# A change to a kernel

A Trainium2 kernel in raw Bass. Each change is traced through the code before it is run; then its result is given, and at the end why.

## The kernel

This version passes the check below. Parts that the changes do not touch are left out, as marked.

~~~python
import concourse.bass as bass
from concourse import mybir
from contextlib import ExitStack
def kernel_body(
    nc, x_in, ctx_t, mask_in, wq_in, wkv_in, wout_in, bout_in, wr_in, ebias_in,
    wg_in, wu_in, wd_in, ws_in, w_in, wvec_in, b_in, wcw_in, bcw_in, wcb_in, bcb_in,
    fg_in, fu_in, fd_in, out,
):
    fp32 = mybir.dt.float32
    bf16 = mybir.dt.bfloat16
    i32 = mybir.dt.int32
    ALU = mybir.AluOpType
    ACT = mybir.ActivationFunctionType
    AX = mybir.AxisListType
    ds = bass.ds
    B, S, D = x_in.shape
    C = ctx_t.shape[2]
    P = 128
    KD = D // P
    INNER = wq_in.shape[1]
    DH = 64
    H = INNER // DH
    HC = INNER // P
    NJ = (C + S - 1) // S
    JR = [min(S, C - j * S) for j in range(NJ)]
    JF = C // S
    E = wr_in.shape[1]
    F = wg_in.shape[1] // (E + 1)
    FT = F * (E + 1)
    FC = (FT + P - 1) // P
    TB = 4
    N4 = TB * S
    NT = B // TB
    G = 512
    FI = fg_in.shape[1]
    FIC = FI // P
    HALF = 4
    UNIT = 2 * HALF
    NU = (C + UNIT - 1) // UNIT
    CP = NU * UNIT
    NEG = -1e30
    ROUND = 12582912.0
    EPS = 1e-5
    NP = B // 2
    ctx = ExitStack()
    with ctx:
        def sb(name, shape, dt=fp32):
            return ctx.enter_context(nc.sbuf_tensor(name, shape, dt))
        def sem(name):
            return ctx.enter_context(nc.semaphore(name))
# ... lines 51 to 57 left out
        half = sb("half", [S, B])
# ... lines 59 to 70 left out
        big = sb("big", [P, 12800])
        qT = big[:, :].rearrange("p (c n) -> p c n", c=HC)
        wg = big[:, 0:KD * FT].rearrange("p (k n) -> p k n", k=KD)
        wu = big[:, KD * FT:2 * KD * FT].rearrange("p (k n) -> p k n", k=KD)
        wd = big[:, 2 * KD * FT:2 * KD * FT + FC * D].rearrange("p (c n) -> p c n", c=FC)
        HW = KD * HALF * S
        zt = [big[:, HW * m:HW * (m + 1)].rearrange("p (k t f) -> p k t f", k=KD, t=HALF) for m in range(2)]
        ht = [big[:, HW * (2 + m):HW * (3 + m)].rearrange("p (k t f) -> p k t f", k=KD, t=HALF) for m in range(2)]
        txtT = [big[:, 6400 + KD * CP * m:6400 + KD * CP * (m + 1)].rearrange("p (k t) -> p k t", k=KD) for m in range(2)]
        o = 6400 + 2 * KD * CP
        cwb = [big[0:S, o + 2 * C * m:o + 2 * C * (m + 1)].rearrange("p (w t) -> p w t", w=2) for m in range(2)]
        o += 4 * C
        assert o <= 12800
        work = sb("work", [P, FC * N4])
# ... lines 85 to 92 left out
        hqT = work[:, 4608:4608 + FIC * S // 2].bitcast(bf16).rearrange("p (c n) -> p c n", c=FIC)
        rho = work[0:S, 0:3 * C].rearrange("p (a t) -> p a t", a=3)
        ee = work[0:S, 3 * C:4 * C]
        o = 4 * C
        raw = work[0:S, o:o + 2 * (UNIT + CP)].rearrange("p (a t) -> p a t", a=2)
        sim = sb("sim", [S, B, NJ, H])
        smax = sb("smax", [S, B, H])
        ssum = sb("ssum", [S, B, H])
# ... lines 101 to 109 left out
        wx = sb("wx", [P, KD, D])
        bcol = sb("bcol", [P, KD])
        wvec = sb("wvec", [P, KD])
        lrow = sb("lrow", [P, HALF * S])
        pairsel = sb("pairsel", [P, 2])
        wc = sb("wc", [P, 2, KD])
        wcrep = sb("wcrep", [P, 2, KD, S])
        bc = sb("bc", [S, 2])
        featT = sb("featT", [P, KD, B * S])
        mrow = sb("mrow", [B, CP], i32)
# ... lines 120 to 124 left out
        rowf = sb("rowf", [1, 3, B])
        table = sb("table", [1, 2, B], i32)
        maskb = sb("maskb", [S, 2, C], i32)
        sm = sb("sm", [S, 8])
        xq = sb("xq", [P, KD, B * S], bf16)
        fq = sb("fq", [P, 3, 2048], bf16)
        fsc = sb("fsc", [P, 4, 3])
# ... lines 132 to 135 left out
        psum = ctx.enter_context(nc.psum_tensor("psum", [P, 8, G], fp32))
        bank = [psum[:, i, :] for i in range(8)]
        s = {}
        for name in (
            "ld_x0 ld_x1 ld_x2 ld_x3 ld_misc ld_wq ld_wkv ld_wout ld_moe ld_ff ld_ctx0 ld_ctx1 ld_mrow ld_mask0 ld_mask1 st_out ident_rdy "
            "sim_zero const p_chain q_ready q_ev qT_ev k_mm prod_rdy sim_mm sim_tp st_ev sim_ev s_chain max_sub exp_done p_rdy "
            "v_mm v_used pv_done tp_done tp_ev o_mm x1_rdy bo_rdy "
            "r_mm sig_done r_chain gw_rdy g_mm silu_done h_rdy d_mm d_used x2_chain "
            "f_mm f_ev tab_chain tab_rdy t_mm t_ev cw_mm cw_ev rho_zero z_rdy t_done rho_mm rho_tp row_ev raw_ev "
            "a_chain e_in e_done w_in w_done x3_rdy "
            "fw_mean fw_bc fw_chain fw_rdy fg_mm fu_mm fs_done fh_chain hq_rdy hT_mm hT_ev fo_mm x4_rdy h_used "
            "c_in c_done ctx_x cnt_mm cnt_in d8 al_rdy").split():
# ... lines 148 to 150 left out
        def sum_of(b, par, u, hf):
            return (zt[hf], featT[:, :, ds(b * S, S)].unsqueeze(2).broadcast_to([P, KD, HALF, S]),
                    txtT[par][:, :, ds(u * UNIT + hf * HALF, HALF)].unsqueeze(3).broadcast_to([P, KD, HALF, S]))
        def row(t, b):
            return t[:, ds(b, 1), :].rearrange("p a d -> p (a d)")
        def chain(eng, sm_, base=0):
            n = [0]
            def link(ins):
                n[0] += 1
                ins.then_inc(sm_, 1)
                eng.wait_ge(sm_, base + n[0])
            return link
        def ln_stats(dve, n, b):
            dve.bn_stats(row(stats, b), row(x, b)).then_inc(lns[n]["ch"], 1)
        def ln_vector(dve, n):
            q = lns[n]
            if n == 0:
                for b in range(B):
                    if b % 4 == 0:
                        dve.wait_ge(s[f"ld_x{b // 4}"], 16)
                    ln_stats(dve, n, b)
            for b in range(B):
                dve.wait_ge(q["ch"], b + 1)
                dve.bn_aggr(meanvar[:, b, :], stats[:, b, :]).then_inc(q["stat"], 1)
            dve.wait_ge(q["stat"], B)
            dve.wait_ge(q["rstd"], 1)
            if n == 3:
                with dve.Fori(0, B) as b:
                    dve.tensor_scalar(row(xl, b), row(x, b),
                                      meanvar[:, ds(b, 1), 0:1].rearrange("p a s -> p (a s)"), rstd[:, ds(b, 1)],
                                      ALU.subtract, ALU.mult).then_inc(q["ch"], 1)
                dve.wait_ge(q["ch"], 2 * B)
                link = chain(dve, q["ch"], 2 * B)
                link(dve.tensor_reduce(amax[:, 0, :], xl[:, :, :], AX.X, ALU.max, apply_absolute_value=True))
                link(dve.tensor_scalar(amax[:, 1, :], amax[:, 0, :], 1e-5, None, ALU.max))
                link(dve.reciprocal(amax[:, 2, :], amax[:, 1, :]))
                link(dve.tensor_scalar(amax[:, 2, :], amax[:, 2, :], 127.0, None, ALU.mult))
                link(dve.tensor_scalar(amax[:, 1, :], amax[:, 1, :], 1.0 / 127.0, None, ALU.mult))
                with dve.Fori(0, NP) as i:
                    for par in range(2):
                        b = 2 * i + par
                        xb = row(xl, b)
                        base = 2 * B + 5 + 4 * i + 2 * par
                        dve.tensor_scalar(xb, xb, amax[:, 2, ds(b, 1)], 127.0, ALU.mult, ALU.min).then_inc(q["ch"], 1)
                        dve.wait_ge(q["ch"], base + 1)
                        dve.tensor_scalar(xb, xb, -128.0, ROUND, ALU.max, ALU.add).then_inc(q["ch"], 1)
                        dve.wait_ge(q["ch"], base + 2)
                        dve.wait_ge(q["T"], b + 1)
                        dve.tensor_scalar(lnN[:, par, :], xb, ROUND, None, ALU.subtract).then_inc(q["x"], 1)
            else:
                with dve.Fori(0, NP) as i:
                    for par in range(2):
                        b = 2 * i + par
                        dve.wait_ge(q["T"], b + 1)
                        dve.tensor_scalar(lnN[:, par, :], row(x, b),
                                          meanvar[:, ds(b, 1), 0:1].rearrange("p a s -> p (a s)"), rstd[:, ds(b, 1)],
                                          ALU.subtract, ALU.mult).then_inc(q["x"], 1)
# ... lines 208 to 213 left out
        def ln_tensor(pe, n):
            q = lns[n]
            pe.sem_inc(q["T"], 2)
            with pe.Fori(0, NP) as i:
                for par in range(2):
                    b = 2 * i + par
                    pe.wait_ge(q["x"], b + 1)
                    pe.wait_ge(q["ev"], b + 1)
                    for k in range(KD):
                        last = pe.transpose(bank[6 + par][:, k * S:(k + 1) * S],
                                            lnN[:, par, k * P:(k + 1) * P], ident[0:S, 0:S])
                    last.then_inc(q["T"], 1)
        def ln_scalar(act, n):
            q = lns[n]
            dst = xq if n == 3 else lnT
            act.sem_inc(q["ev"], 2)
            with act.Fori(0, NP) as i:
                for par in range(2):
                    b = 2 * i + par
                    act.wait_ge(q["T"], b + 3)
                    act.activation(dst[:, :, ds(b * S, S)],
                                   bank[6 + par][:, 0:KD * S].rearrange("p (k s) -> p k s", k=KD),
                                   ACT.Copy).then_inc(q["ev"], 1)
        def ln_done(eng, n):
            eng.wait_ge(lns[n]["ev"], B + 2)
        @block.sync
        def _(sp):
            for g in range(0, B, 4):
                sp.dma_start(x[:, g:g + 4, :], x_in[g:g + 4].rearrange("b s d -> s b d")).then_inc(s[f"ld_x{g // 4}"], 16)
            sp.dma_start(wq, wq_in.rearrange("(k p) n -> p k n", p=P)).then_inc(s["ld_wq"], 16)
            sp.dma_start(wkv, wkv_in.rearrange("(k p) n -> p k n", p=P)).then_inc(s["ld_wkv"], 16)
            def load_ctx(b, par, used, count):
                if used is not None:
                    sp.wait_ge(used, count)
                sp.dma_start(ctxb[:, par, :, :], ctx_t[ds(b, 1), :, :].rearrange("a (k p) c -> p (a k) c", p=P)
                             ).then_inc(s[f"ld_ctx{par}"], 16)
            load_ctx(0, 0, None, 0)
            load_ctx(1, 1, None, 0)
            sp.dma_start(wout[:, :, :], wout_in.rearrange("(c p) n -> p c n", p=P)).then_inc(s["ld_wout"], 16)
            with sp.Fori(1, NP) as i:
                for par in range(2):
                    load_ctx(2 * i + par, par, s["k_mm"], HC // 2 * (2 * i + par - 1))
            sp.wait_ge(s["k_mm"], HC // 2 * B)
            load_ctx(0, 0, None, 0)
            load_ctx(1, 1, None, 0)
            sp.wait_ge(s["prod_rdy"], B * (HC // 2) + 2)
            sp.dma_start(wg, wg_in.rearrange("(k p) n -> p k n", p=P)).then_inc(s["ld_moe"], 16)
            sp.dma_start(wu, wu_in.rearrange("(k p) n -> p k n", p=P)).then_inc(s["ld_moe"], 16)
            with sp.Fori(1, NP) as i:
                for par in range(2):
                    load_ctx(2 * i + par, par, s["v_mm"], NJ * (2 * i + par - 1))
            full = FT // P
            sp.dma_start(wd[:, 0:full, :], wd_in[0:full * P].rearrange("(c p) n -> p c n", p=P)).then_inc(s["ld_moe"], 16)
            sp.dma_start(wd[0:FT - full * P, full, :], wd_in[full * P:FT, :]).then_inc(s["ld_moe"], 16)
            sp.wait_ge(s["v_mm"], NJ * B)
            def load_mask(b, par):
                sp.dma_start(maskb[:, par, :], mask_in[ds(b, 1), :].broadcast_to([S, C])
                             ).then_inc(s[f"ld_mask{par}"], 16)
            for par in range(2):
                load_ctx(par, par, None, 0)
                load_mask(par, par)
            sp.dma_start(fw[0].rearrange("p (k n) -> p k n", k=KD), fg_in.rearrange("(k p) n -> p k n", p=P)).then_inc(s["ld_ff"], 16)
            sp.dma_start(fw[1].rearrange("p (k n) -> p k n", k=KD), fu_in.rearrange("(k p) n -> p k n", p=P)).then_inc(s["ld_ff"], 16)
            sp.dma_start(fw[2].rearrange("p (k n) -> p k n", k=FIC), fd_in.rearrange("(k p) n -> p k n", p=P)).then_inc(s["ld_ff"], 16)
            with sp.Fori(1, NP) as i:
                for par in range(2):
                    b = 2 * i + par
                    load_ctx(b, par, s["ctx_x"], b - 1)
                    sp.wait_ge(s["e_in"], b - 1)
                    load_mask(b, par)
            with sp.Fori(0, NP) as i:
                sp.wait_ge(s["x4_rdy"], 2 * i + 4)
                sp.dma_start(out[ds(2 * i, 2)].rearrange("b s d -> s b d"), x[:, ds(2 * i, 2), :]).then_inc(s["st_out"], 16)
            sp.wait_ge(s["st_out"], 16 * NP)
        @block.gpsimd
        def _(pool):
            link = chain(pool, s["p_chain"])
            link(pool.memset(ident[:, :], 0.0))
            pool.affine_select(out=ident[:, :], in_=ident[:, :], compare_op=ALU.not_equal, fill=1.0,
                               base=0, pattern=[[-1, P]], channel_multiplier=1).then_inc(s["ident_rdy"], 1)
            pool.wait_ge(s["ident_rdy"], 1)
            link(pool.memset(half[:, :], -0.5))
            link(pool.memset(ones[:, :], 1.0))
            link(pool.memset(pairsel[:, :], 0.0))
            for n in range(4):
                link(pool.memset(pairsel[32 * n:32 * n + 1, n // 2:n // 2 + 1], 1.0))
            link(pool.memset(headsel[:, :, :], 0.0))
            link(pool.memset(headsel[0:DH, 0, 0:1], 1.0))
            link(pool.memset(headsel[0:DH, 1, 2:3], 1.0))
            link(pool.memset(headsel[DH:P, 1, 3:4], 1.0))
            link(pool.memset(mrow[:, C:CP], 0))
            link(pool.iota(kdowni[:, :], pattern=[[-1, NU]], base=NU, channel_multiplier=0))
            link(pool.iota(down8i[:, :], pattern=[[-1, E]], base=E, channel_multiplier=0))
            pool.memset(headsel[DH:P, 0, 1:2], 1.0).then_inc(s["const"], 1)
            pool.dma_start(mrow[:, 0:C], mask_in).then_inc(s["ld_mrow"], 16)
            small = [(wr[:, :, :], wr_in.rearrange("(k p) n -> p k n", p=P)),
                     (ebias[:, :], ebias_in.rearrange("(a n) -> a n", a=1).broadcast_to([S, E])),
                     (bout[:, :], bout_in.rearrange("(a n) -> a n", a=1).broadcast_to([S, D])),
                     (wsx[:, :, :], ws_in.rearrange("(k p) n -> p k n", p=P)),
                     (wx[:, :, :], w_in.rearrange("(k p) n -> p k n", p=P)),
                     (bc[:, 0:1], bcw_in.rearrange("(a n) -> a n", a=1).broadcast_to([S, 1])),
                     (bc[:, 1:2], bcb_in.rearrange("(a n) -> a n", a=1).broadcast_to([S, 1]))]
            for dst, src in small:
                pool.dma_start(dst, src).then_inc(s["ld_misc"], 16)
            with nc.allow_non_contiguous_dma(reason="256 values each, once"):
                for dst, src in ((bcol[:, :], b_in.rearrange("a (k p) -> p (a k)", p=P)),
                                 (wvec[:, :], wvec_in.rearrange("(k p) a -> p (k a)", p=P)),
                                 (wc[:, 0, :], wcw_in.rearrange("a (k p) -> p (a k)", p=P)),
                                 (wc[:, 1, :], wcb_in.rearrange("a (k p) -> p (a k)", p=P))):
                    pool.dma_start(dst, src).then_inc(s["ld_misc"], 16)
            pool.wait_ge(s["const"], 1)
            ln_gpsimd(pool, 0)
            pool.wait_ge(s["ld_misc"], 16 * 11)
            pool.wait_ge(lns[0]["x"], B)
            pool.tensor_tensor(x[:, :, :], x[:, :, :], bout[:, :].unsqueeze(1).broadcast_to([S, B, D]), ALU.add
                               ).then_inc(s["bo_rdy"], 1)
            pool.sem_inc(s["pv_done"], 2)
            with pool.Fori(0, NP) as i:
                for par in range(2):
                    b = 2 * i + par
                    for j in range(1, NJ):
                        n = JR[j]
                        pool.wait_ge(s["v_used"], NJ * b + j + 3)
                        if j > 1:
                            pool.wait_ge(s["pv_done"], (NJ - 1) * b + j + 1)
                        pool.tensor_tensor(pacc[par][0:n, :], pacc[par][0:n, :], ptmp[(par * (NJ - 1) + j - 1) % 2][0:n, :],
                                           ALU.add).then_inc(s["pv_done"], 1)
            ln_gpsimd(pool, 1)
            ln_gpsimd(pool, 2)
            ln_gpsimd(pool, 3)
        @block.tensor
        def _(pe):
# ... lines 346 to 380 left out
            pe.sem_inc(s["sim_mm"], 2)
# ... lines 382 to 486 left out
            def project_ctx(b, par, i):
                pe.wait_ge(s[f"ld_ctx{par}"], 2 * 16 * (B // 2) + 16 * i + 16)
                pe.wait_ge(s["t_ev"], b + 1)
                for m in range(KD):
                    for k in range(KD):
                        last = pe.matmul(bank[m][:, 0:C], wsx[:, k, m * P:(m + 1) * P], ctxb[:, par, k, :],
                                         start=(k == 0), stop=(k == KD - 1))
                last.then_inc(s["t_mm"], 1)
                pe.wait_ge(s["cw_ev"], b + 1)
                for m in range(2):
                    for k in range(KD):
                        last = pe.matmul(bank[2 + m][0:S, 0:C], wcrep[:, m, k, :], ctxb[:, par, k, :],
                                         start=(k == 0), stop=(k == KD - 1))
                last.then_inc(s["ctx_x"], 1)
            def turn_logits(unit, b):
                pe.wait_ge(s["row_ev"], unit + b + 1)
                pe.wait_ge(s["raw_ev"], unit + b)
                for t in range(HALF):
                    last = pe.matmul(bank[6][0:S, 2 * t:2 * t + 2], lrow[:, t * S:(t + 1) * S], pairsel[:, :],
                                     start=True, stop=True)
                last.then_inc(s["rho_tp"], 1)
            def logits(b):
                first = pe.value_load(table[0:1, 0, ds(b, 1)], min_val=0, max_val=NU - 1)
                ends = pe.value_load(table[0:1, 1, ds(b, 1)], min_val=1, max_val=B * NU)
                with pe.Fori(first, NU) as u:
                    for hf in range(2):
                        q = 2 * (ends + u) + hf
                        pe.wait_ge(s["t_done"], q + 3)
                        if hf == 0:
                            pe.wait_ge(s["row_ev"], ends + u + b + 1)
                        for k in range(KD):
                            n = 32 * (KD * hf + k)
                            last = pe.matmul(bank[4][n:n + 1, 0:HALF * S], wvec[:, k:k + 1],
                                             ht[hf][:, k, :, :], start=True, stop=True)
                        last.then_inc(s["rho_mm"], 1)
                        if hf == 0:
                            turn_logits(ends + u, b)
                turn_logits(ends + NU, b)
            pe.wait_ge(s["fw_mean"], 3)
            pe.matmul(bank[7][:, 0:3], ones[:, :], fsc[:, 0, :], start=True, stop=True).then_inc(s["fw_bc"], 1)
            pe.wait_ge(s["tab_rdy"], 1)
            pe.wait_ge(s["rho_zero"], 1)
            pe.wait_ge(s["c_done"], 1)
            pe.sem_inc(s["rho_tp"], NU)
            pe.sem_inc(s["rho_mm"], 2 * NU + 2)
            project_ctx(0, 0, 0)
            with pe.Fori(0, NP - 1) as i:
                for par in range(2):
                    b = 2 * i + par
                    project_ctx(b + 1, 1 - par, i + par)
                    logits(b)
            project_ctx(B - 1, 1, NP - 1)
            logits(B - 2)
            logits(B - 1)
            pe.wait_ge(s["x3_rdy"], B + 2)
            ln_tensor(pe, 3)
            ln_done(pe, 3)
# ... lines 544 to 555 left out
            def down(b, par):
                pe.wait_ge(s["hq_rdy"], b + 1)
                pe.wait_ge(s["hT_ev"], b + 1)
                for c in range(FIC):
                    last = pe.transpose(bank[4].bitcast(bf16)[:, c * S:(c + 1) * S],
                                        hq[:, c * P:(c + 1) * P], ident16[0:S, 0:S])
                last.then_inc(s["hT_mm"], 1)
                pe.wait_ge(s["hT_ev"], b + 2)
                pe.wait_ge(s["x4_rdy"], b + 1)
                for c in range(FIC):
                    last = pe.matmul(bank[6 + par][0:S, 0:D], hqT[:, c, :], fq[:, 2, c * D:(c + 1) * D],
                                     start=(c == 0), stop=(c == FIC - 1))
                last.then_inc(s["fo_mm"], 1)
# ... lines 569 to 575 left out
            down(B - 1, 1)
        @block.scalar
        def _(act):
            ln_scalar(act, 0)
            act.sem_inc(s["q_ev"], 2)
            with act.Fori(0, NT) as t:
                for c in range(HC):
# ... lines 583 to 585 left out
            act.sem_inc(s["st_ev"], 2)
# ... lines 587 to 603 left out
            act.wait_ge(s["r_mm"], 1)
            act.activation(rt[:, 0, :, :], bank[7][0:S, 0:B * E].rearrange("p (b e) -> p b e", b=B), ACT.Sigmoid
                           ).then_inc(s["sig_done"], 1)
            with act.Fori(0, NT) as t:
                for c in range(FC):
                    w = min(P, FT - c * P)
                    act.wait_ge(s["g_mm"], t * FC + c + 1)
# ... lines 611 to 613 left out
            act.sem_inc(s["f_ev"], 2)
            act.sem_inc(s["t_ev"], 1)
            act.sem_inc(s["cw_ev"], 1)
            for name in ("row_ev", "raw_ev"):
                act.sem_inc(s[name], NU)
            act.sem_inc(s["t_done"], 2 * NU + 2)
            act.wait_ge(s["ld_misc"], 16 * 11)
            with act.Fori(0, NT) as t:
                for m in range(KD):
                    act.wait_ge(s["f_mm"], t * KD + m + 1)
                    act.activation(featT[:, m, ds(t * N4, N4)], bank[m][:, 0:N4], ACT.Identity, bias=bcol[:, m:m + 1]
                                   ).then_inc(s["f_ev"], 1)
            def copy_ctx(b, par):
                act.wait_ge(s["t_mm"], b + 1)
                act.activation(txtT[par][:, :, 0:C], psum[:, 0:KD, 0:C], ACT.Copy).then_inc(s["t_ev"], 1)
                act.wait_ge(s["ctx_x"], b + 1)
                act.wait_ge(s["x3_rdy"], b + 1)
                act.activation(cwb[par], psum[0:S, 2:4, 0:C], ACT.Copy).then_inc(s["cw_ev"], 1)
            def copy_rows():
                act.activation(lrow[:, :], bank[4][:, 0:HALF * S], ACT.Copy).then_inc(s["row_ev"], 1)
            def copy_turned(col, par):
                act.activation(raw[:, par, ds(col, UNIT)].rearrange("p (h t) -> p t h", h=2),
                               bank[6][0:S, 0:UNIT].rearrange("p (t h) -> p t h", t=HALF),
                               ACT.Copy).then_inc(s["raw_ev"], 1)
            def tanhs(b, par):
                first = act.value_load(table[0:1, 0, ds(b, 1)], min_val=0, max_val=NU - 1)
                ends = act.value_load(table[0:1, 1, ds(b, 1)], min_val=1, max_val=B * NU)
                with act.Fori(first, NU) as u:
                    for hf in range(2):
                        q = 2 * (ends + u) + hf
                        act.wait_ge(s["z_rdy"], q + 3)
                        act.wait_ge(s["rho_mm"], q + 1)
                        act.activation(ht[hf], zt[hf], ACT.Tanh).then_inc(s["t_done"], 1)
                        if hf == 0:
                            act.wait_ge(s["rho_mm"], q + 2)
                            act.wait_ge(s["rho_tp"], ends + u + b)
                            copy_rows()
                    turned = act.to_reg(ends + u + b + 1)
                    act.wait_ge(s["tab_rdy"], 1)
                    act.wait_ge(s["rho_tp"], turned)
                    copy_turned(u * UNIT, par)
                act.wait_ge(s["rho_mm"], 2 * ends + 2 * NU + 2)
                act.wait_ge(s["rho_tp"], ends + NU + b)
                copy_rows()
                act.wait_ge(s["rho_tp"], ends + NU + b + 1)
                copy_turned(NU * UNIT, par)
            def weigh(b):
                act.wait_ge(s["e_in"], b + 1)
                act.activation(ee[:, :], rho[:, 1, :], ACT.Exp, bias=sm[:, 0:1], accum_out=sm[:, 1:2]
                               ).then_inc(s["e_done"], 1)
                act.wait_ge(s["w_in"], b + 1)
                for m in range(2):
                    last = act.activation(sm[:, 5 + m:6 + m], sm[:, 2 + m:3 + m], ACT.Tanh,
                                          bias=bc[:, m:m + 1], scale=sm[:, 4:5])
                last.then_inc(s["w_done"], 1)
            act.wait_ge(s["rho_zero"], 1)
            copy_ctx(0, 0)
            copy_ctx(1, 1)
            tanhs(0, 0)
            with act.Fori(0, NP - 1) as i:
                for d in (1, 2):
                    b = 2 * i + d
                    tanhs(b, d % 2)
                    weigh(b - 1)
                    copy_ctx(b + 1, (d + 1) % 2)
            tanhs(B - 1, 1)
            weigh(B - 2)
            weigh(B - 1)
            ln_scalar(act, 3)
            act.wait_ge(s["al_rdy"], 2)
            act.sem_inc(s["fs_done"], 2)
# ... lines 685 to 707 left out
        def _(dve):
# ... lines 709 to 725 left out
            dve.tensor_copy(table[:, 1, :], rowf[:, 1, :]).then_inc(s["tab_rdy"], 1)
            dve.wait_ge(s["ld_misc"], 16 * 11)
            dve.tensor_copy(wcrep[:, :, :, :], wc[:, :, :].unsqueeze(3).broadcast_to([P, 2, KD, S])
                            ).then_inc(s["c_done"], 1)
            dve.memset(sim[:, :, NJ - 1, :], NEG).then_inc(s["s_chain"], 1)
            dve.wait_ge(s["s_chain"], 1)
            for n in (4, 5):
                dve.memset(bank[n][:, 0:C], 0.0).then_inc(s["sim_zero"], 1)
            dve.sem_inc(s["prod_rdy"], 2)
            dve.sem_inc(s["sim_ev"], 1)
# ... lines 736 to 809 left out
            def each(t):
                return t.unsqueeze(2).broadcast_to([S, B, E])
# ... lines 812 to 862 left out
                qlink(dve.tensor_scalar(fw[m], fw[m], fsc[:, 2, m:m + 1], 1.0, ALU.mult, ALU.min))
                qlink(dve.tensor_scalar(fw[m], fw[m], -1.0, ROUND, ALU.max, ALU.add))
                qlink(dve.tensor_scalar(fq[:, m, :], fw[m], ROUND, None, ALU.subtract))
            for par in range(2):
                link(dve.memset(txtT[par][:, :, C:CP], 0.0))
                link(dve.memset(raw[:, par, :], 0.0))
            link(dve.memset(bank[6][0:S, 0:UNIT], 0.0))
            dve.memset(bank[4][:, 0:HALF * S], 0.0).then_inc(s["rho_zero"], 1)
            dve.sem_inc(s["x3_rdy"], 2)
            dve.sem_inc(s["z_rdy"], 2 * NU + 2)
            dve.wait_ge(s["f_ev"], NT * KD + 2)
            def sums(b, par):
                first = dve.value_load(table[0:1, 0, ds(b, 1)], min_val=0, max_val=NU - 1)
                ends = dve.value_load(table[0:1, 1, ds(b, 1)], min_val=1, max_val=B * NU)
                this = dve.to_reg(b + 2)
                dve.wait_ge(s["tab_rdy"], 1)
                dve.wait_ge(s["t_ev"], this)
                with dve.Fori(first, NU) as u:
                    for hf in range(2):
                        q = 2 * (ends + u) + hf
                        dve.wait_ge(s["t_done"], q + 1)
                        dve.tensor_tensor(*sum_of(b, par, u, hf), ALU.add).then_inc(s["z_rdy"], 1)
            NS = 6
            def attend(b, par, i):
                ends = dve.value_load(table[0:1, 1, ds(b, 1)], min_val=1, max_val=B * NU)
                link = chain(dve, s["a_chain"], NS * b)
                dve.wait_ge(s["raw_ev"], ends + NU + b + 1)
                dve.wait_ge(s[f"ld_mask{par}"], 16 * i + 16)
                link(dve.tensor_scalar(rho[:, 0, :], maskb[:, par, :], -1.0, 1.0, ALU.mult, ALU.add))
                link(dve.scalar_tensor_tensor(rho[:, 1, :], rho[:, 0, :], NEG, raw[:, par, UNIT:UNIT + C],
                                              ALU.mult, ALU.add))
                dve.tensor_reduce(sm[:, 0:1], rho[:, 1, :], AX.X, ALU.max, negate=True).then_inc(s["e_in"], 1)
                dve.wait_ge(s["e_in"], b + 1)
                dve.wait_ge(s["e_done"], b + 1)
                dve.wait_ge(s["cw_ev"], b + 2)
                for m in range(2):
                    link(dve.tensor_tensor_reduce(out=rho[:, 2, :], in0=ee[:, :], in1=cwb[par][:, m, :], scale=1.0,
                                                  scalar=0.0, op0=ALU.mult, op1=ALU.add, accum_out=sm[:, 2 + m:3 + m]))
                dve.reciprocal(sm[:, 4:5], sm[:, 1:2]).then_inc(s["w_in"], 1)
                link(dve.tensor_scalar(lnN[:, 0, :], row(x, b), meanvar[:, ds(b, 1), 0], rstd[:, ds(b, 1)],
                                       ALU.subtract, ALU.mult))
                dve.wait_ge(s["w_done"], b + 1)
                link(dve.tensor_scalar(lnN[:, 0, :], lnN[:, 0, :], sm[:, 5:6], sm[:, 6:7], ALU.mult, ALU.add))
                dve.tensor_tensor(row(x, b), row(x, b), lnN[:, 0, :], ALU.add).then_inc(s["x3_rdy"], 1)
                dve.wait_ge(s["x3_rdy"], b + 3)
                ln_stats(dve, 3, b)
            sums(0, 0)
            with dve.Fori(0, NP - 1) as i:
                for d in (1, 2):
                    sums(2 * i + d, d % 2)
                    attend(2 * i + d - 1, (d + 1) % 2, i)
            sums(B - 1, 1)
            attend(B - 2, 0, NP - 1)
            attend(B - 1, 1, NP - 1)
            dve.wait_ge(s["x3_rdy"], B + 2)
            ln_vector(dve, 3)
            for m in range(2):
# ... lines 920 to 923 left out
            NH = 7
# ... lines 925 to 942 left out
            def residual4(b, par):
                dve.wait_ge(s["fo_mm"], b + 2)
                dve.scalar_tensor_tensor(row(x, b), bank[6 + par][0:S, 0:D], hm[:, par, 2:3], row(x, b),
                                         ALU.mult, ALU.add).then_inc(s["x4_rdy"], 1)
# ... lines 947 to 954 left out
def kernel(**inputs):
# ... lines 956 to 960 left out
    def experts(routed, shared):
        e, d, f = routed.shape
        return _np.concatenate([routed.transpose(1, 0, 2).reshape(d, e * f), shared], axis=1)
# ... lines 964 to 978 left out
    for name, a in laid.items():
        a = _np.ascontiguousarray(a)
        arrays[f"in_{name}_dram"] = a
        args.append(nc.dram_tensor(f"in_{name}_dram", a.shape, _mybir.dt.from_np(a.dtype), kind="ExternalInput").ap())
    shape, dtype = v["x"].shape, v["x"].dtype
    args.append(nc.dram_tensor("out_0_dram", shape, _mybir.dt.from_np(dtype), kind="ExternalOutput").ap())
# ... lines 985 to 988 left out
~~~

## The check

Each version is built for the chip and then run in the instruction-level simulator with its race detector on. The run must end, and the outputs must be finite and agree with the reference within bounds. A version can fail by a data race, a semaphore race, a deadlock, NaN or inf, wrong values, a read of memory that it has not written, or a refusal by the build. The simulator fills memory that was never written with NaN and refuses most reads of bytes that still belong to an earlier tile.

## Change 1, to the kernel above

~~~diff
--- before.py
+++ after.py
@@ -35,9 +35,11 @@
     FI = fg_in.shape[1]
     FIC = FI // P
     HALF = 4
-    UNIT = 2 * HALF
+    HALVES = 4
+    UNIT = HALVES * HALF
     NU = (C + UNIT - 1) // UNIT
     CP = NU * UNIT
+    PAD = CP - C
     NEG = -1e30
     ROUND = 12582912.0
     EPS = 1e-5
@@ -74,8 +76,8 @@
         wu = big[:, KD * FT:2 * KD * FT].rearrange("p (k n) -> p k n", k=KD)
         wd = big[:, 2 * KD * FT:2 * KD * FT + FC * D].rearrange("p (c n) -> p c n", c=FC)
         HW = KD * HALF * S
-        zt = [big[:, HW * m:HW * (m + 1)].rearrange("p (k t f) -> p k t f", k=KD, t=HALF) for m in range(2)]
-        ht = [big[:, HW * (2 + m):HW * (3 + m)].rearrange("p (k t f) -> p k t f", k=KD, t=HALF) for m in range(2)]
+        zt = [big[:, HW * m:HW * (m + 1)].rearrange("p (k t f) -> p k t f", k=KD, t=HALF) for m in range(HALVES)]
+        ht = [big[:, HW * m:HW * (m + 1)].rearrange("p (k t f) -> p k t f", k=KD, t=HALF) for m in range(HALVES, 2 * HALVES)]
         txtT = [big[:, 6400 + KD * CP * m:6400 + KD * CP * (m + 1)].rearrange("p (k t) -> p k t", k=KD) for m in range(2)]
         o = 6400 + 2 * KD * CP
         cwb = [big[0:S, o + 2 * C * m:o + 2 * C * (m + 1)].rearrange("p (w t) -> p w t", w=2) for m in range(2)]
@@ -93,8 +95,7 @@
         hqT = work[:, 4608:4608 + FIC * S // 2].bitcast(bf16).rearrange("p (c n) -> p c n", c=FIC)
         rho = work[0:S, 0:3 * C].rearrange("p (a t) -> p a t", a=3)
         ee = work[0:S, 3 * C:4 * C]
-        o = 4 * C
-        raw = work[0:S, o:o + 2 * (UNIT + CP)].rearrange("p (a t) -> p a t", a=2)
+        lrow = work[:, 4 * C:4 * C + HALF * S]
         sim = sb("sim", [S, B, NJ, H])
         smax = sb("smax", [S, B, H])
         ssum = sb("ssum", [S, B, H])
@@ -110,8 +111,8 @@
         wx = sb("wx", [P, KD, D])
         bcol = sb("bcol", [P, KD])
         wvec = sb("wvec", [P, KD])
-        lrow = sb("lrow", [P, HALF * S])
-        pairsel = sb("pairsel", [P, 2])
+        wpair = sb("wpair", [P, KD, 3])
+        rowsel = sb("rowsel", [P, HALVES])
         wc = sb("wc", [P, 2, KD])
         wcrep = sb("wcrep", [P, 2, KD, S])
         bc = sb("bc", [S, 2])
@@ -125,7 +126,7 @@
         rowf = sb("rowf", [1, 3, B])
         table = sb("table", [1, 2, B], i32)
         maskb = sb("maskb", [S, 2, C], i32)
-        sm = sb("sm", [S, 8])
+        sm = sb("sm", [S, 9])
         xq = sb("xq", [P, KD, B * S], bf16)
         fq = sb("fq", [P, 3, 2048], bf16)
         fsc = sb("fsc", [P, 4, 3])
@@ -138,10 +139,10 @@
         s = {}
         for name in (
             "ld_x0 ld_x1 ld_x2 ld_x3 ld_misc ld_wq ld_wkv ld_wout ld_moe ld_ff ld_ctx0 ld_ctx1 ld_mrow ld_mask0 ld_mask1 st_out ident_rdy "
-            "sim_zero const p_chain q_ready q_ev qT_ev k_mm prod_rdy sim_mm sim_tp st_ev sim_ev s_chain max_sub exp_done p_rdy "
+            "sim_zero act_set wp_rdy const p_chain q_ready q_ev qT_ev k_mm prod_rdy sim_mm sim_tp st_ev sim_ev s_chain max_sub exp_done p_rdy "
             "v_mm v_used pv_done tp_done tp_ev o_mm x1_rdy bo_rdy "
             "r_mm sig_done r_chain gw_rdy g_mm silu_done h_rdy d_mm d_used x2_chain "
-            "f_mm f_ev tab_chain tab_rdy t_mm t_ev cw_mm cw_ev rho_zero z_rdy t_done rho_mm rho_tp row_ev raw_ev "
+            "f_mm f_ev tab_chain tab_rdy t_mm t_ev cw_mm cw_ev rho_zero z_rdy t_done rho_mm rho_tp row_ev "
             "a_chain e_in e_done w_in w_done x3_rdy "
             "fw_mean fw_bc fw_chain fw_rdy fg_mm fu_mm fs_done fh_chain hq_rdy hT_mm hT_ev fo_mm x4_rdy h_used "
             "c_in c_done ctx_x cnt_mm cnt_in d8 al_rdy").split():
@@ -279,7 +280,7 @@
                 for par in range(2):
                     b = 2 * i + par
                     load_ctx(b, par, s["ctx_x"], b - 1)
-                    sp.wait_ge(s["e_in"], b - 1)
+                    sp.wait_ge(s["e_in"], b + 1)
                     load_mask(b, par)
             with sp.Fori(0, NP) as i:
                 sp.wait_ge(s["x4_rdy"], 2 * i + 4)
@@ -294,18 +295,20 @@
             pool.wait_ge(s["ident_rdy"], 1)
             link(pool.memset(half[:, :], -0.5))
             link(pool.memset(ones[:, :], 1.0))
-            link(pool.memset(pairsel[:, :], 0.0))
+            link(pool.memset(rowsel[:, :], 0.0))
             for n in range(4):
-                link(pool.memset(pairsel[32 * n:32 * n + 1, n // 2:n // 2 + 1], 1.0))
+                link(pool.affine_select(out=rowsel[32 * n:32 * n + 2, n // 2::2], in_=rowsel[32 * n:32 * n + 2, n // 2::2],
+                                        compare_op=ALU.not_equal, fill=1.0, base=0, pattern=[[-1, 2]],
+                                        channel_multiplier=1))
             link(pool.memset(headsel[:, :, :], 0.0))
             link(pool.memset(headsel[0:DH, 0, 0:1], 1.0))
             link(pool.memset(headsel[0:DH, 1, 2:3], 1.0))
             link(pool.memset(headsel[DH:P, 1, 3:4], 1.0))
-            link(pool.memset(mrow[:, C:CP], 0))
+            link(pool.memset(mrow[:, 0:PAD], 0))
             link(pool.iota(kdowni[:, :], pattern=[[-1, NU]], base=NU, channel_multiplier=0))
             link(pool.iota(down8i[:, :], pattern=[[-1, E]], base=E, channel_multiplier=0))
             pool.memset(headsel[DH:P, 0, 1:2], 1.0).then_inc(s["const"], 1)
-            pool.dma_start(mrow[:, 0:C], mask_in).then_inc(s["ld_mrow"], 16)
+            pool.dma_start(mrow[:, PAD:CP], mask_in).then_inc(s["ld_mrow"], 16)
             small = [(wr[:, :, :], wr_in.rearrange("(k p) n -> p k n", p=P)),
                      (ebias[:, :], ebias_in.rearrange("(a n) -> a n", a=1).broadcast_to([S, E])),
                      (bout[:, :], bout_in.rearrange("(a n) -> a n", a=1).broadcast_to([S, D])),
@@ -498,46 +501,49 @@
                         last = pe.matmul(bank[2 + m][0:S, 0:C], wcrep[:, m, k, :], ctxb[:, par, k, :],
                                          start=(k == 0), stop=(k == KD - 1))
                 last.then_inc(s["ctx_x"], 1)
-            def turn_logits(unit, b):
-                pe.wait_ge(s["row_ev"], unit + b + 1)
-                pe.wait_ge(s["raw_ev"], unit + b)
+            def logits(unit, h):
+                pe.wait_ge(s["t_done"], HALVES * unit + h + HALVES + 1)
+                if h == 0:
+                    pe.wait_ge(s["row_ev"], unit + 1)
+                for k in range(KD):
+                    n = 32 * (KD * (h % 2) + k)
+                    last = pe.matmul(bank[4][n:n + 2, 0:HALF * S], wpair[:, k, 1 - h // 2:3 - h // 2],
+                                     ht[h][:, k, :, :], start=(h < 2), stop=(h >= 2), skip_group_check=True)
+                last.then_inc(s["rho_mm"], 1)
+            def turn_logits(unit, u, par):
+                pe.wait_ge(s["row_ev"], unit + 2)
+                turned = bank[6 + par][0:S, 0:CP].rearrange("p (u h t) -> p u t h", h=HALVES, t=HALF)
                 for t in range(HALF):
-                    last = pe.matmul(bank[6][0:S, 2 * t:2 * t + 2], lrow[:, t * S:(t + 1) * S], pairsel[:, :],
-                                     start=True, stop=True)
+                    last = pe.matmul(turned[:, ds(u, 1), t, :].rearrange("p a h -> p (a h)"),
+                                     lrow[:, t * S:(t + 1) * S], rowsel[:, :], start=True, stop=True)
                 last.then_inc(s["rho_tp"], 1)
-            def logits(b):
+            def all_logits(b, par):
                 first = pe.value_load(table[0:1, 0, ds(b, 1)], min_val=0, max_val=NU - 1)
                 ends = pe.value_load(table[0:1, 1, ds(b, 1)], min_val=1, max_val=B * NU)
+                pe.wait_ge(s["e_in"], b + 1)
                 with pe.Fori(first, NU) as u:
-                    for hf in range(2):
-                        q = 2 * (ends + u) + hf
-                        pe.wait_ge(s["t_done"], q + 3)
-                        if hf == 0:
-                            pe.wait_ge(s["row_ev"], ends + u + b + 1)
-                        for k in range(KD):
-                            n = 32 * (KD * hf + k)
-                            last = pe.matmul(bank[4][n:n + 1, 0:HALF * S], wvec[:, k:k + 1],
-                                             ht[hf][:, k, :, :], start=True, stop=True)
-                        last.then_inc(s["rho_mm"], 1)
-                        if hf == 0:
-                            turn_logits(ends + u, b)
-                turn_logits(ends + NU, b)
+                    for h in range(1, HALVES):
+                        logits(ends + u, h)
+                    logits(ends + u + 1, 0)
+                    turn_logits(ends + u, u, par)
             pe.wait_ge(s["fw_mean"], 3)
             pe.matmul(bank[7][:, 0:3], ones[:, :], fsc[:, 0, :], start=True, stop=True).then_inc(s["fw_bc"], 1)
             pe.wait_ge(s["tab_rdy"], 1)
             pe.wait_ge(s["rho_zero"], 1)
             pe.wait_ge(s["c_done"], 1)
-            pe.sem_inc(s["rho_tp"], NU)
-            pe.sem_inc(s["rho_mm"], 2 * NU + 2)
+            pe.wait_ge(s["wp_rdy"], 2)
+            pe.sem_inc(s["rho_tp"], NU + 1)
+            pe.sem_inc(s["rho_mm"], HALVES * (NU + 1))
             project_ctx(0, 0, 0)
+            logits(NU, 0)
             with pe.Fori(0, NP - 1) as i:
                 for par in range(2):
                     b = 2 * i + par
                     project_ctx(b + 1, 1 - par, i + par)
-                    logits(b)
+                    all_logits(b, par)
             project_ctx(B - 1, 1, NP - 1)
-            logits(B - 2)
-            logits(B - 1)
+            all_logits(B - 2, 0)
+            all_logits(B - 1, 1)
             pe.wait_ge(s["x3_rdy"], B + 2)
             ln_tensor(pe, 3)
             ln_done(pe, 3)
@@ -576,6 +582,9 @@
             down(B - 1, 1)
         @block.scalar
         def _(act):
+            act.wait_ge(s["const"], 1)
+            act.activation(sm[:, 7:8], half[:, 0:1], ACT.Copy).then_inc(s["act_set"], 1)
+            act.wait_ge(s["act_set"], 1)
             ln_scalar(act, 0)
             act.sem_inc(s["q_ev"], 2)
             with act.Fori(0, NT) as t:
@@ -604,6 +613,8 @@
             act.wait_ge(s["r_mm"], 1)
             act.activation(rt[:, 0, :, :], bank[7][0:S, 0:B * E].rearrange("p (b e) -> p b e", b=B), ACT.Sigmoid
                            ).then_inc(s["sig_done"], 1)
+            act.activation(sm[:, 7:8], half[:, 0:1], ACT.Silu).then_inc(s["act_set"], 1)
+            act.wait_ge(s["act_set"], 2)
             with act.Fori(0, NT) as t:
                 for c in range(FC):
                     w = min(P, FT - c * P)
@@ -614,71 +625,66 @@
             act.sem_inc(s["f_ev"], 2)
             act.sem_inc(s["t_ev"], 1)
             act.sem_inc(s["cw_ev"], 1)
-            for name in ("row_ev", "raw_ev"):
-                act.sem_inc(s[name], NU)
-            act.sem_inc(s["t_done"], 2 * NU + 2)
+            act.sem_inc(s["row_ev"], NU)
+            act.sem_inc(s["t_done"], HALVES * (NU + 1))
             act.wait_ge(s["ld_misc"], 16 * 11)
             with act.Fori(0, NT) as t:
                 for m in range(KD):
                     act.wait_ge(s["f_mm"], t * KD + m + 1)
                     act.activation(featT[:, m, ds(t * N4, N4)], bank[m][:, 0:N4], ACT.Identity, bias=bcol[:, m:m + 1]
                                    ).then_inc(s["f_ev"], 1)
-            def copy_ctx(b, par):
+            def copy_txt(b, par):
                 act.wait_ge(s["t_mm"], b + 1)
-                act.activation(txtT[par][:, :, 0:C], psum[:, 0:KD, 0:C], ACT.Copy).then_inc(s["t_ev"], 1)
+                act.activation(txtT[par][:, :, PAD:CP], psum[:, 0:KD, 0:C], ACT.Copy).then_inc(s["t_ev"], 1)
+            def copy_cw(b, par):
                 act.wait_ge(s["ctx_x"], b + 1)
-                act.wait_ge(s["x3_rdy"], b + 1)
                 act.activation(cwb[par], psum[0:S, 2:4, 0:C], ACT.Copy).then_inc(s["cw_ev"], 1)
-            def copy_rows():
-                act.activation(lrow[:, :], bank[4][:, 0:HALF * S], ACT.Copy).then_inc(s["row_ev"], 1)
-            def copy_turned(col, par):
-                act.activation(raw[:, par, ds(col, UNIT)].rearrange("p (h t) -> p t h", h=2),
-                               bank[6][0:S, 0:UNIT].rearrange("p (t h) -> p t h", t=HALF),
-                               ACT.Copy).then_inc(s["raw_ev"], 1)
-            def tanhs(b, par):
+            def copy_rows(unit):
+                act.wait_ge(s["rho_mm"], HALVES * unit + 2 * HALVES)
+                act.wait_ge(s["rho_tp"], unit + 1)
+                act.activation(lrow, bank[4][:, 0:HALF * S], ACT.Copy).then_inc(s["row_ev"], 1)
+            def tanhs(b):
                 first = act.value_load(table[0:1, 0, ds(b, 1)], min_val=0, max_val=NU - 1)
                 ends = act.value_load(table[0:1, 1, ds(b, 1)], min_val=1, max_val=B * NU)
                 with act.Fori(first, NU) as u:
-                    for hf in range(2):
-                        q = 2 * (ends + u) + hf
-                        act.wait_ge(s["z_rdy"], q + 3)
+                    for h in range(HALVES):
+                        q = HALVES * (ends + u) + h
+                        act.wait_ge(s["z_rdy"], q + HALVES + 1)
                         act.wait_ge(s["rho_mm"], q + 1)
-                        act.activation(ht[hf], zt[hf], ACT.Tanh).then_inc(s["t_done"], 1)
-                        if hf == 0:
-                            act.wait_ge(s["rho_mm"], q + 2)
-                            act.wait_ge(s["rho_tp"], ends + u + b)
-                            copy_rows()
-                    turned = act.to_reg(ends + u + b + 1)
-                    act.wait_ge(s["tab_rdy"], 1)
-                    act.wait_ge(s["rho_tp"], turned)
-                    copy_turned(u * UNIT, par)
-                act.wait_ge(s["rho_mm"], 2 * ends + 2 * NU + 2)
-                act.wait_ge(s["rho_tp"], ends + NU + b)
-                copy_rows()
-                act.wait_ge(s["rho_tp"], ends + NU + b + 1)
-                copy_turned(NU * UNIT, par)
-            def weigh(b):
-                act.wait_ge(s["e_in"], b + 1)
+                        act.activation(ht[h], zt[h], ACT.Tanh).then_inc(s["t_done"], 1)
+                        if h == 0:
+                            copy_rows(ends + u - 1)
+            def exps(b):
+                act.wait_ge(s["e_in"], b + 3)
                 act.activation(ee[:, :], rho[:, 1, :], ACT.Exp, bias=sm[:, 0:1], accum_out=sm[:, 1:2]
                                ).then_inc(s["e_done"], 1)
+            def weights(b):
                 act.wait_ge(s["w_in"], b + 1)
                 for m in range(2):
                     last = act.activation(sm[:, 5 + m:6 + m], sm[:, 2 + m:3 + m], ACT.Tanh,
                                           bias=bc[:, m:m + 1], scale=sm[:, 4:5])
                 last.then_inc(s["w_done"], 1)
+            act.activation(sm[:, 7:8], half[:, 0:1], ACT.Exp).then_inc(s["act_set"], 1)
             act.wait_ge(s["rho_zero"], 1)
-            copy_ctx(0, 0)
-            copy_ctx(1, 1)
-            tanhs(0, 0)
+            for b in range(2):
+                copy_txt(b, b)
+                copy_cw(b, b)
+            tanhs(0)
+            tanhs(1)
             with act.Fori(0, NP - 1) as i:
-                for d in (1, 2):
-                    b = 2 * i + d
-                    tanhs(b, d % 2)
-                    weigh(b - 1)
-                    copy_ctx(b + 1, (d + 1) % 2)
-            tanhs(B - 1, 1)
-            weigh(B - 2)
-            weigh(B - 1)
+                for par in range(2):
+                    b = 2 * i + par
+                    exps(b)
+                    copy_txt(b + 2, par)
+                    weights(b)
+                    copy_cw(b + 2, par)
+                    tanhs(b + 2)
+            ends = act.value_load(table[0:1, 1, B - 1:B], min_val=1, max_val=B * NU)
+            copy_rows(ends + NU - 1)
+            act.sem_inc(s["t_done"], 1)
+            for b in (B - 2, B - 1):
+                exps(b)
+                weights(b)
             ln_scalar(act, 3)
             act.wait_ge(s["al_rdy"], 2)
             act.sem_inc(s["fs_done"], 2)
@@ -727,6 +733,9 @@
             dve.wait_ge(s["ld_misc"], 16 * 11)
             dve.tensor_copy(wcrep[:, :, :, :], wc[:, :, :].unsqueeze(3).broadcast_to([P, 2, KD, S])
                             ).then_inc(s["c_done"], 1)
+            dve.memset(wpair[:, :, :], 0.0).then_inc(s["wp_rdy"], 1)
+            dve.wait_ge(s["wp_rdy"], 1)
+            dve.tensor_copy(wpair[:, :, 1], wvec[:, :]).then_inc(s["wp_rdy"], 1)
             dve.memset(sim[:, :, NJ - 1, :], NEG).then_inc(s["s_chain"], 1)
             dve.wait_ge(s["s_chain"], 1)
             for n in (4, 5):
@@ -863,14 +872,14 @@
                 qlink(dve.tensor_scalar(fw[m], fw[m], fsc[:, 2, m:m + 1], 1.0, ALU.mult, ALU.min))
                 qlink(dve.tensor_scalar(fw[m], fw[m], -1.0, ROUND, ALU.max, ALU.add))
                 qlink(dve.tensor_scalar(fq[:, m, :], fw[m], ROUND, None, ALU.subtract))
+            dve.wait_ge(s["f_ev"], NT * KD + 2)
             for par in range(2):
-                link(dve.memset(txtT[par][:, :, C:CP], 0.0))
-                link(dve.memset(raw[:, par, :], 0.0))
-            link(dve.memset(bank[6][0:S, 0:UNIT], 0.0))
+                link(dve.memset(txtT[par][:, :, 0:PAD], 0.0))
+                link(dve.memset(bank[6 + par][:, 0:CP], 0.0))
             dve.memset(bank[4][:, 0:HALF * S], 0.0).then_inc(s["rho_zero"], 1)
             dve.sem_inc(s["x3_rdy"], 2)
-            dve.sem_inc(s["z_rdy"], 2 * NU + 2)
-            dve.wait_ge(s["f_ev"], NT * KD + 2)
+            dve.sem_inc(s["e_in"], 2)
+            dve.sem_inc(s["z_rdy"], HALVES * (NU + 1))
             def sums(b, par):
                 first = dve.value_load(table[0:1, 0, ds(b, 1)], min_val=0, max_val=NU - 1)
                 ends = dve.value_load(table[0:1, 1, ds(b, 1)], min_val=1, max_val=B * NU)
@@ -878,27 +887,32 @@
                 dve.wait_ge(s["tab_rdy"], 1)
                 dve.wait_ge(s["t_ev"], this)
                 with dve.Fori(first, NU) as u:
-                    for hf in range(2):
-                        q = 2 * (ends + u) + hf
+                    for h in range(HALVES):
+                        q = HALVES * (ends + u) + h
                         dve.wait_ge(s["t_done"], q + 1)
-                        dve.tensor_tensor(*sum_of(b, par, u, hf), ALU.add).then_inc(s["z_rdy"], 1)
+                        dve.tensor_tensor(*sum_of(b, par, u, h), ALU.add).then_inc(s["z_rdy"], 1)
             NS = 6
-            def attend(b, par, i):
+            def mask_logits(b, par, i):
                 ends = dve.value_load(table[0:1, 1, ds(b, 1)], min_val=1, max_val=B * NU)
                 link = chain(dve, s["a_chain"], NS * b)
-                dve.wait_ge(s["raw_ev"], ends + NU + b + 1)
+                this = dve.to_reg(ends + NU + 1)
                 dve.wait_ge(s[f"ld_mask{par}"], 16 * i + 16)
                 link(dve.tensor_scalar(rho[:, 0, :], maskb[:, par, :], -1.0, 1.0, ALU.mult, ALU.add))
-                link(dve.scalar_tensor_tensor(rho[:, 1, :], rho[:, 0, :], NEG, raw[:, par, UNIT:UNIT + C],
+                dve.wait_ge(s["rho_tp"], this)
+                link(dve.scalar_tensor_tensor(rho[:, 1, :], rho[:, 0, :], NEG, bank[6 + par][0:S, PAD:CP],
                                               ALU.mult, ALU.add))
                 dve.tensor_reduce(sm[:, 0:1], rho[:, 1, :], AX.X, ALU.max, negate=True).then_inc(s["e_in"], 1)
-                dve.wait_ge(s["e_in"], b + 1)
+            def sum_ctx(b, par):
+                link = chain(dve, s["a_chain"], NS * b + 4)
                 dve.wait_ge(s["e_done"], b + 1)
                 dve.wait_ge(s["cw_ev"], b + 2)
-                for m in range(2):
-                    link(dve.tensor_tensor_reduce(out=rho[:, 2, :], in0=ee[:, :], in1=cwb[par][:, m, :], scale=1.0,
-                                                  scalar=0.0, op0=ALU.mult, op1=ALU.add, accum_out=sm[:, 2 + m:3 + m]))
+                link(dve.tensor_tensor_reduce(out=rho[:, 2, :], in0=ee[:, :], in1=cwb[par][:, 0, :], scale=1.0,
+                                              scalar=0.0, op0=ALU.mult, op1=ALU.add, accum_out=sm[:, 2:3]))
+                link(dve.tensor_tensor_reduce(out=rho[:, 2, :], in0=ee[:, :], in1=cwb[par][:, 1, :], scale=1.0,
+                                              scalar=0.0, op0=ALU.mult, op1=ALU.add, accum_out=sm[:, 3:4]))
                 dve.reciprocal(sm[:, 4:5], sm[:, 1:2]).then_inc(s["w_in"], 1)
+            def residual3(b):
+                link = chain(dve, s["a_chain"], NS * b + 2 + NS)
                 link(dve.tensor_scalar(lnN[:, 0, :], row(x, b), meanvar[:, ds(b, 1), 0], rstd[:, ds(b, 1)],
                                        ALU.subtract, ALU.mult))
                 dve.wait_ge(s["w_done"], b + 1)
@@ -907,13 +921,22 @@
                 dve.wait_ge(s["x3_rdy"], b + 3)
                 ln_stats(dve, 3, b)
             sums(0, 0)
-            with dve.Fori(0, NP - 1) as i:
-                for d in (1, 2):
-                    sums(2 * i + d, d % 2)
-                    attend(2 * i + d - 1, (d + 1) % 2, i)
-            sums(B - 1, 1)
-            attend(B - 2, 0, NP - 1)
-            attend(B - 1, 1, NP - 1)
+            sums(1, 1)
+            mask_logits(0, 0, 0)
+            dve.sem_inc(s["a_chain"], 2)
+            sum_ctx(0, 0)
+            with dve.Fori(1, NP) as i:
+                for par in range(2):
+                    b = 2 * i + par
+                    sums(b, par)
+                    mask_logits(b - 1, 1 - par, i + par - 1)
+                    residual3(b - 2)
+                    sum_ctx(b - 1, 1 - par)
+            mask_logits(B - 1, 1, NP - 1)
+            residual3(B - 2)
+            sum_ctx(B - 1, 1)
+            dve.sem_inc(s["a_chain"], 2)
+            residual3(B - 1)
             dve.wait_ge(s["x3_rdy"], B + 2)
             ln_vector(dve, 3)
             for m in range(2):
~~~

### Trace

1. The diff, hunk by hunk.
- Constants: `HALVES = 4`, `UNIT` 8 to 16, new `PAD = CP - C`.
- `big`: `zt` and `ht` become four slots each, `HW` columns apiece.
- `work`: `raw` goes and `lrow` moves in at column 4C.
- SBUF: `pairsel` becomes `rowsel`; `wpair` [P, KD, 3] is new; `sm` grows to 9 columns.
- Semaphores: `act_set` and `wp_rdy` added, `raw_ev` removed; `e_in` gets a start of 2.
- Sync: the mask reload waits for `e_in` at b + 1.
- Pool: `rowsel` filled by `affine_select`; mask padding moves to the front of `mrow`.
- PE: `logits(unit, h)`, `turn_logits` into bank 6 + par, `all_logits`, and a new `logits(NU, 0)` after `project_ctx(0, 0, 0)`.
- ACT: three dummy activations, `copy_ctx` split into `copy_txt` and `copy_cw`, `copy_rows(unit)`, `tanhs`, `exps`, `weights`, new main order.
- DVE: `wpair` fill, memsets moved behind `f_ev`, `attend` split into `mask_logits`, `sum_ctx`, `residual3`, new main order.

2. Slots in `big`. `zt` takes 0 to 4·HW and `ht` takes 4·HW to 8·HW, with `txtT` at 6400. Does 8·HW stay at or below 6400? HW = KD·4·S. `project_ctx` uses banks 0 to KD − 1 for text and 2, 3 for weights, and `n = 32 * (KD * (h % 2) + k)` must stay at or below 96, so KD is at most 2. HW is then at most 8·S, and 8·HW fits for S up to 100. S itself is not printed, so this total is left open; nothing printed contradicts it.

3. Row layout in bank 4. For h = 0 the stationary slice is `wpair[:, k, 1:3]` = [wvec, 0]; for h = 2 it is `wpair[:, k, 0:2]` = [0, wvec]. With KD = 2, h = 0 starts partitions 0-1 and 32-33, and h = 2 adds to the same rows; h = 1 and 3 use 64-65 and 96-97. Could one start clear another group's bits? The Trainium skill's PSUM page states that the start flag clears the bank by the 32-partition quadrants written, and the quadrants here are separate for each open pair. Row 32n carries h = n // 2, row 32n + 1 carries h = n // 2 + 2, matching `rowsel[32 * n:32 * n + 2, n // 2::2]`. The layout is consistent.

4. `wpair` bytes: the DVE memset raises `wp_rdy` to 1, DVE waits, the copy raises it to 2, and PE waits for 2. `wvec` is loaded before, under `ld_misc` 176. Ordered. `lrow` is written whole by `copy_rows` before `turn_logits` reads it, closed by `pe.wait_ge(s["row_ev"], unit + 2)`.

5. Numbering of units. The old starts (`z_rdy` 2NU + 2, wait q + 3) give a first unit of NU, since `ends` is the cumulative count. New: `z_rdy` starts at 4NU + 4; the first sum makes 4NU + 5, and tanh with q = 4NU waits for q + 5 = 4NU + 5. Slot reuse: sum q needs tanh q − 4, which leaves `t_done` at q + 1, the value waited for. Tanh q needs `rho_mm` at q + 1, which logits q − 4 gives. These steady counts agree.

6. Row counts. `row_ev` starts at NU. The first `copy_rows(ends + u - 1)` is `copy_rows(NU - 1)`; it waits for `rho_mm` 4NU + 4 and `rho_tp` NU, both met by the initial increments, and makes `row_ev` NU + 1. Generally `copy_rows(m)` leaves m + 2, which `turn_logits(m)` waits for, and `logits(m + 1, 0)` waits for the same m + 2. Consistent, provided the engines reach these lines.

7. First trip across engines. PE issues `project_ctx(0, 0, 0)`: `t_ev` 1 is the ACT start, so `t_mm` becomes 1 and later `ctx_x` 1. Its next line is `logits(NU, 0)`. That waits on `t_done` for `HALVES * unit + h + HALVES + 1` = 4NU + 5, then on `row_ev` for NU + 1.

8. Who brings `t_done` to 4NU + 5? The printed increments are `act.sem_inc(s["t_done"], HALVES * (NU + 1))`, which gives 4NU + 4, one per Tanh in `tanhs`, and `act.sem_inc(s["t_done"], 1)` at the tail. So the first Tanh of `tanhs(0)` is required.

9. When does ACT reach `tanhs(0)`? Its order is `for b in range(2): copy_txt(b, b); copy_cw(b, b)` and only then `tanhs(0)`. Trip b = 0 waits for `t_mm` 1 and `ctx_x` 1, both supplied by `project_ctx(0, 0, 0)`. Trip b = 1 runs `act.wait_ge(s["t_mm"], 2)`. The second `t_mm` increment belongs to `project_ctx(1, 1, 0)`, the first line inside PE's `Fori`, after `logits(NU, 0)`.

10. Can anything break this ring? PE waits for a Tanh that stands behind ACT's wait for `t_mm` 2, and `t_mm` 2 stands behind PE's wait. `last.then_inc(s["t_mm"], 1)` in `project_ctx` is its only printed source; the wait for b + 1 to cover projection b shows that no initial credit is needed, and a credit would have let the previous version copy a bank too early. DVE cannot help: `sums(0, 0)` proceeds once `t_ev` is 2 and raises `z_rdy`, but does not touch `t_mm` or `t_done`. In the previous version PE ran `project_ctx(0)`, then `project_ctx(1)`, before any logits, so ACT could pass both copies; the new call sits between them. PE and ACT stop for good.

11. Remaining places. In the steady loop, `all_logits(b)` ends with the next batch's first logits, whose Tanh is issued by ACT before `exps(b)`, and whose sums DVE issues before `mask_logits(b)`; that part would not block. DVE's `a_chain` bases run 2, then 4 to 6 after `sem_inc` 2, matching `NS * b + 4`. The third dummy activation writes `sm[:, 7:8]`, which no printed line reads. The moved memsets of banks 6 and 7 precede `rho_zero`, for which PE waits.

12. Weighing. The ring in steps 7 to 10 depends on no data and no timing: it closes on every schedule in the first batch, before any use of the turned logits. The sizes in step 2 are open but not shown to fail. The forecast is a deadlock between the tensor and scalar queues.

Verdict before the run: it deadlocks (chance of passing: 4 in 100).

### Result

The version deadlocked.

~~~text
DeadlockException: Deadlock detected!
simulate(): machine quiescent with 9 timeline(s) still parked — deadlock:
  Core 0: ACT waits for PE, PE waits for ACT.
  The program has branches, so an instruction said to be still to come may never run.
  Core 0: ACT is stuck at I-2324 (Activation, kernel.py:638): t_mm (Sem157) is 1 and must be >= 2. PE I-1339 (Matmult, kernel.py:495) would add 1, but comes 10 instructions after I-1318, where PE is stuck; 2 more instructions would add to it.
  Core 0: PE is stuck at I-1318 (EventSemaphore, just before kernel.py:510): t_done (Sem163) is 96 and must be >= 97. ACT I-2360 (Activation, kernel.py:654) would add 1, but comes 12 instructions after I-2324, where ACT is stuck; 16 more instructions would add to it.
  Core 0: PL is stuck at I-328 (TensorScalarPtr, kernel.py:212): ln3_stat (Sem215) is 0 and must be >= 16. DVE I-4589 (BNStatsAggregate, kernel.py:175) would add 1, but comes 194 instructions after I-5161, where DVE is stuck; 15 more instructions would add to it.
  Core 0: SP is stuck at I-4938 (FusedRegOps, just before kernel.py:271): e_in (Sem168) is 2 and must be >= 3. DVE I-4187 (TensorReduce, kernel.py:904) would add 1, but comes 44 instructions after I-5161, where DVE is stuck; 3 more instructions would add to it.
  Core 0: DVE is stuck at I-5161 (FusedRegOps, just before k
~~~

## Trying a fix

Steps 7 to 10 of the trace found this ring. ACT stops in `copy_txt(1, 1)` with `t_mm` 1 against 2, PE in `logits(NU, 0)` with `t_done` 96 against 97. A repair must issue `tanhs(0)` before the second copy; the DVE, SP and Pool stops only follow.

~~~diff
--- before.py
+++ after.py
@@ -670,6 +670,5 @@
                 copy_txt(b, b)
                 copy_cw(b, b)
-            tanhs(0)
-            tanhs(1)
+                tanhs(b)
             with act.Fori(0, NP - 1) as i:
                 for par in range(2):
~~~

After copying batch 0, `t_ev` and `cw_ev` are 2, so `sums(0, 0)` runs, the first Tanh brings `t_done` to 97, and PE can project batch 1 and go on feeding `tanhs(0)`. `tanhs(1)` then supplies the closing row copy of batch 0. The steady order already alternates copies and tanhs. The recounted `a_chain` and `e_in` values agree; the risk is a hidden fault in left-out users of `work`, `big` or the mask table. Chance of passing: 81 in 100.

The patched version passed the check.

The run confirms that `tanhs(b)` inside the prologue loop cures the ring, and the check found no second fault; a chip was not tried. With the patch `copy_txt(1, 1)`, and with it `sums(1, 1)`, follows all of `tanhs(0)`. "A repair must issue `tanhs(0)` before the second copy" is too strong: PE could instead run `project_ctx(1, 1, 0)` before `logits(NU, 0)`.

## Why change 1 failed

The rule that decides the case is the code's semaphore arithmetic, with each engine taking its waits in program order. Before the change PE projected batches 0 and 1 before any logits, so both of ACT's copies could end before the first Tanh. A chip would hang too: the Trainium skill's page on debugging hangs names unsatisfiable semaphore waits as a cause, and its TensorE page limits reordering to pulling weight loads ahead of matmuls.

The trace in hindsight. Steps 7 to 10 decided it and hold: the run stopped ACT and PE at exactly the two waits that they name.

Step 2 left the total in `big` open because S is not printed. The patched version keeps the same `zt` and `ht`, and its outputs agree with the reference, so the check found no fault there. The steady-loop claims in step 11 were not reached in the failing run. Those lines stay as they were in the patched version, whose run ended, which bears them out.

To carry over. When one engine's first consumer step is hoisted ahead of a later producer step, list each engine's instructions up to its first blocking wait and check that the awaited increment does not stand behind a wait of the other engine that itself needs an increment from behind the first wait; here the prologue order mattered although the steady counts agreed.
